# A change to a kernel

A Trainium2 kernel in raw Bass. Each change is traced through the code before it is run; then its result is given, and at the end why.

## The inputs

From the reference program:

~~~python
kernel_name = 'mk_decoder_postln_d1_seqx_r2_d1cd95'
~~~

The reference program's inputs, by name, type and shape:

~~~text
x: float32 [4, 1024, 512]
ctx_1024: float32 [4, 1024, 512]
L0_attn_wq: float32 [512, 1024]
L0_attn_wk: float32 [512, 1024]
L0_attn_wv: float32 [512, 1024]
L0_attn_wo: float32 [1024, 512]
L0_attn_rel_emb: float32 [32, 16]
L0_xattn_Wq: float32 [512, 512]
L0_xattn_bq: float32 [512]
L0_xattn_Wk: float32 [512, 512]
L0_xattn_bk: float32 [512]
L0_xattn_Wv: float32 [512, 512]
L0_xattn_bv: float32 [512]
L0_xattn_Er: float32 [1024, 32]
L0_ffn_Wg: float32 [512, 16]
L0_ffn_bg: float32 [16]
L0_ffn_w1: float32 [16, 512, 512]
L0_ffn_b1: float32 [16, 1]
L0_ffn_w2: float32 [16, 512, 512]
L0_ffn_b2: float32 [16, 1]
L0_ffn_w3: float32 [16, 512, 512]
L0_ffn_b3: float32 [16, 1]
~~~

## The kernel

This version passes the check below. Parts that the changes do not touch are left out, as marked.

~~~python
from contextlib import ExitStack
import numpy as np
import concourse.bass as bass
from concourse import mybir
F32 = mybir.dt.float32
F32R = mybir.dt.float32r
U32 = mybir.dt.uint32
ALU = mybir.AluOpType
ACT = mybir.ActivationFunctionType
AX = mybir.AxisListType
P = 128
S, D = 1024, 512
DC = D // P
ST = S // P
HALF = 512
HEADS = 16
DKV = 64
PAIRS = HEADS // 2
INNER = HEADS * DKV
IC = INNER // P
BUCKETS = 32
LINE = 2 * S
TOEP = 2 * S - P
DH = 32
QUADS = HEADS * DH // P
HPQ = P // DH
VW = DH + 2
LEAD = 6
XSCALE = float(DH) ** -0.5
E, TOPK = 16, 128
EPS = 1e-5
BIG = 3.0e38
EXTRA = 2
WXN = 3 * DC * P + EXTRA
def decoder_layer(nc, x, xT, cT, wqkv, wo, rel, onehot, wx, bv, erT, wg, bg, w1, b1, w2, b2, w3, b3,
                  row_base, ident_in, out):
    B = x.shape[0]
    ROWS = B * E
    with ExitStack() as ctx:
        def dram(name, shape):
            return nc.dram_tensor(name, shape, F32, kind="Internal").ap()
        lines_d = dram("lines_d", [HEADS, LINE])
        rows_d = dram("rows_d", [HEADS, P, LINE])
        skew_d = dram("skew_d", [HPQ * ST, P * S])
        x2_d = dram("x2_d", [B * S, D])
        y_d = dram("y_d", [B * S, D])
        logit_d = dram("logit_d", [B, E, S])
        def sem(name):
            return ctx.enter_context(nc.semaphore(name))
        psum = ctx.enter_context(nc.psum_tensor("psum", [P, 8, HALF], F32))
        SLOT = [psum[:, 0:2, :].rearrange("p a n -> p (a n)"), psum[:, 2:4, :].rearrange("p a n -> p (a n)")]
        PT = [psum[:, 4, :], psum[:, 5, :]]
        OB = [psum[:, 6, :], psum[:, 7, :]]
# ... lines 54 to 73 left out
        scores_ready = sem("scores_ready")
        rel_ready = sem("rel_ready")
        pt_for_act = sem("pt_for_act")
        pt_for_dve = sem("pt_for_dve")
        o_ready = sem("o_ready")
# ... lines 79 to 86 left out
        evac_by_act = sem("evac_by_act")
        evac_by_dve = sem("evac_by_dve")
        y_added = sem("y_added")
        probs_ready = sem("probs_ready")
        pt_by_act = sem("pt_by_act")
        pt_by_dve = sem("pt_by_dve")
        o_free = sem("o_free")
        norm_ready = sem("norm_ready")
        logits_copied = sem("logits_copied")
        max_ready = sem("max_ready")
        var_ready = sem("var_ready")
        root_ready = sem("root_ready")
        rel_copied = sem("rel_copied")
        rel_buf_free = sem("rel_buf_free")
        rel_stored = [sem(f"rel_stored{i}") for i in range(4)]
        skew_loaded = [sem(f"skew_loaded{i}") for i in range(4)]
        skew_free = sem("skew_free")
        masked = sem("masked")
# ... lines 105 to 107 left out
        dve_self = sem("dve_self")
        def sbp(name, shape, dt=F32):
            return ctx.enter_context(nc.sbuf_tensor(name, shape, dt))
# ... lines 111 to 124 left out
        def sb(name, shape, dt=F32):
            return attn.enter_context(nc.sbuf_tensor(name, shape, dt))
# ... lines 127 to 136 left out
        stack = sb("stack", [P, 2 * HPQ, S], F32R)
        vt = sb("vt", [P, ST, 2, P])
        vx = sb("vx", [P, ST, HPQ, VW])
        sc = [sb(f"sc{i}", [P, S]) for i in range(3)]
        nmax = sb("nmax", [P, 4])
        pts = [sb(f"pts{i}", [P, ST, HALF]) for i in range(2)]
        ptx = [pts[i][:, 0:2, :].rearrange("p a n -> p (a n)") for i in range(2)]
        rs = sb("rs", [P, HALF])
        big = sb("big", [P, IC, S])
        relb = [big[:, i, :] for i in range(4)]
        skw = [big[:, 4 + i, :] for i in range(4)]
        er_stack = sb("er_stack", [P, S], F32R)
        bv_sb = sb("bv_sb", [P, D])
        rx = sb("rx", [P, 2])
# ... lines 151 to 154 left out
        HI, LO = (slice(0, DKV), slice(DKV, P)), (slice(DKV, P), slice(0, DKV))
# ... lines 156 to 161 left out
        block = attn.enter_context(nc.Block())
        def width(t):
            return P * (t + 1)
        CONSTS = [(ident[:, :], ident_in), (wg_sb[:, :, :], wg.rearrange("(c p) e -> p c e", p=P)),
                  (bg_sb[:, :], bg.rearrange("(e a) -> e a", a=1)),
                  (bias1[:, :], b1.rearrange("e a -> a e").to_broadcast([P, E])),
                  (bias2[:, :], b2.rearrange("e a -> a e").to_broadcast([P, E])),
# ... lines 169 to 172 left out
        NCONST = 16 * len(CONSTS)
        @block.sync
        def _(sp):
# ... lines 176 to 188 left out
            with sp.Fori(0, B) as b:
# ... lines 190 to 198 left out
                with sp.Fori(0, PAIRS) as hp:
# ... lines 200 to 204 left out
                    for i in range(2):
# ... lines 206 to 208 left out
                        skewed = base[:, P - 1:P - 1 + P * (LINE - 1)].rearrange("a (p n) -> (a p) n", n=LINE - 1)
                        sp.dma_start(table[i][:, :], skewed[:, 0:TOEP]).then_inc(table_loaded[i], 16)
                sp.wait_ge(ct_free, 1)
                sp.sem_inc(ct_free, -1)
                sp.dma_start(ct, cT[bass.ds(b, 1), :, :].rearrange("a p n -> (a p) n")
                             .rearrange("p (c n) -> p c n", c=DC)).then_inc(ct_loaded, 16)
                with sp.Fori(0, QUADS) as qd:
# ... lines 216 to 226 left out
                                             part[DH * h:DH * h + DH, :].bitcast(F32)
                                             ).then_inc(stacked[h], 16)
                    LAG = 3
                    for i in range(HPQ * ST + LAG):
                        if i < HPQ * ST:
                            w = width(i % ST)
                            sp.wait_ge(rel_copied, i + 1)
                            sp.dma_start(skew_d[i, 0:P * w].rearrange("(p n) -> p n", n=w),
                                         relb[i % 4][:, 0:w]).then_inc(rel_stored[i % 4], 16)
                        j = i - LAG
                        if j >= 0:
                            w = width(j % ST)
                            sp.wait_ge(rel_stored[j % 4], 16 * (j // 4 + 1))
                            sp.sem_inc(rel_buf_free, 1)
                            sp.wait_ge(skew_free, j + 1)
                            skewed = skew_d[j, P - 1:P - 1 + P * (w - 1)].rearrange("(p n) -> p n", n=w - 1)
                            src = bass.AP(tensor=skewed.tensor, offset=skewed.offset, ap=[[w - 1, P], [1, w]])
                            sp.dma_start(skw[j % 4][:, 0:w], src).then_inc(skew_loaded[j % 4], 16)
                    sp.sem_inc(rel_copied, -HPQ * ST)
                    sp.sem_inc(skew_free, -HPQ * ST)
                    for i in range(4):
                        sp.sem_inc(rel_stored[i], -16 * (HPQ * ST // 4))
                sp.wait_ge(x2_ready, 1)
                sp.sem_inc(x2_ready, -1)
                for dst in (x2_d, y_d):
# ... lines 252 to 260 left out
        def _(pool):
            pool.memset(vt[:, :, 0, DKV:P], 1.0)
            pool.memset(vt[:, :, 1, 0:DKV], 1.0)
            pool.memset(vx[:, :, :, DH:VW], 1.0).then_inc(ones_set, 1)
            with pool.Fori(0, B) as b:
                with pool.Fori(0, QUADS) as qd:
                    for i in range(HPQ * ST):
                        t = i % ST
                        pool.wait_ge(skew_loaded[i % 4], 16 * (i // 4 + 1))
                        last = skw[i % 4][:, P * t:P * t + P]
                        pool.affine_select(out=last, in_=last, compare_op=ALU.is_ge, fill=-BIG, base=0,
                                           pattern=[[-1, P]], channel_multiplier=1).then_inc(masked, 1)
                    for i in range(4):
                        pool.sem_inc(skew_loaded[i], -16 * (HPQ * ST // 4))
        @block.scalar
        def _(act):
            def exp_tile(k, buf, n):
                act.wait_ge(max_ready, k + 1)
                act.activation(sc[buf][:, 0:n], sc[buf][:, 0:n], ACT.Exp, bias=nmax[:, buf:buf + 1],
                               scale=-1.0).then_inc(probs_ready, 1)
            def root_of_variance():
                act.wait_ge(var_ready, 1)
                act.sem_inc(var_ready, -1)
                act.activation(root[:, :], veps[:, :], ACT.Sqrt).then_inc(root_ready, 1)
            def even_transposes():
                for t in range(0, ST, 2):
                    act.wait_ge(pt_for_act, t // 2 + 1)
                    act.copy(xt[:, :, P * t:P * t + P], PT[0].rearrange("p (c n) -> p c n", c=DC)
                             ).then_inc(pt_by_act, 1)
                act.sem_inc(pt_for_act, -(ST // 2))
            act.wait_ge(line_made, 1)
            act.copy(line_sb, psum[0:HEADS, 0:4, :]).then_inc(line_copied, 1)
            act.sem_inc(rel_buf_free, 4)
            act.wait_ge(const_loaded, NCONST)
            with act.Fori(0, B):
                with act.Fori(0, PAIRS):
# ... lines 297 to 307 left out
                    for h in range(2):
                        ins = act.copy(vt[:, 0:4, h, DKV * h:DKV * h + DKV],
                                       PT[0].rearrange("p (t h d) -> p t h d", t=4, h=2)[:, :, h, :])
                    ins.then_inc(evac_by_act, 1)
                    for k in range(2 * ST + 2):
                        if k >= 2:
                            j = k - 2
                            t = j % 4
                            act.wait_ge(pt_for_act, j + 1)
                            act.copy(pts[j // 4 % 2][:, 0:4, P * t:P * t + P],
                                     PT[0].rearrange("p (c n) -> p c n", c=4)).then_inc(pt_by_act, 1)
                        if k < 2 * ST:
                            exp_tile(k, k % 3, S)
# ... lines 321 to 324 left out
                with act.Fori(0, QUADS):
                    for n, hi in enumerate((q_hi, k_hi)):
                        act.wait_ge(proj_for_act, n + 1)
                        act.activation(hi, SLOT[n], ACT.Identity, bias=wx_sb[:, WXN - 2 + n:WXN - 1 + n]
                                       ).then_inc(hi_ready, 1)
                    act.sem_inc(proj_for_act, -2)
                    def copy_rel(i):
                        w = width(i % ST)
                        act.wait_ge(rel_ready, i + 1)
                        act.wait_ge(rel_buf_free, i + 1)
                        act.copy(relb[i % 4][:, 0:w], SLOT[0][:, 0:w]).then_inc(evac_by_act, 1)
                    for i in range(LEAD):
                        copy_rel(i)
                    for i in range(HPQ * ST):
                        if i + LEAD < HPQ * ST:
                            copy_rel(i + LEAD)
                        exp_tile(i, i % 3, width(i % ST))
                    act.sem_inc(max_ready, -HPQ * ST)
                    act.sem_inc(rel_ready, -HPQ * ST)
                    act.sem_inc(rel_buf_free, -HPQ * ST)
                root_of_variance()
                even_transposes()
        @block.vector
        def _(dve):
            def done(ins):
                ins.then_inc(dve_self, 1)
                dve.wait_ge(dve_self, 1)
                dve.sem_inc(dve_self, -1)
            def normalize_rows():
                for t in range(ST):
                    ins = dve.bn_aggr(mv[:, t, :], stats[:, t, :])
                done(ins)
                dve.tensor_scalar(veps[:, :], mv[:, :, 1], EPS, None, ALU.add).then_inc(var_ready, 1)
                dve.wait_ge(root_ready, 1)
                dve.sem_inc(root_ready, -1)
# ... lines 360 to 364 left out
                for t in range(ST):
                    dve.tensor_scalar(xr[:, t, :], xr[:, t, :], mv[:, t, 0:1], rstd[:, t:t + 1],
                                      ALU.subtract, ALU.mult).then_inc(norm_ready, 1)
            def odd_transposes():
                for t in range(1, ST, 2):
                    dve.wait_ge(pt_for_dve, t // 2 + 1)
                    dve.tensor_copy(xt[:, :, P * t:P * t + P], PT[1].rearrange("p (c n) -> p c n", c=DC)
                                    ).then_inc(pt_by_dve, 1)
                dve.sem_inc(pt_for_dve, -(ST // 2))
            dve.wait_ge(ones_set, 1)
# ... lines 375 to 378 left out
            with dve.Fori(0, B):
                with dve.Fori(0, PAIRS) as hp:
                    dve.wait_ge(hi_ready, 1)
                    for h in range(2):
                        ins = dve.tensor_tensor(q_st[h][LO[h], :], SLOT[0][HI[h], :],
                                                q_st[h][HI[h], :].bitcast(F32), ALU.subtract)
                    ins.then_inc(evac_by_dve, 1)
                    dve.wait_ge(hi_ready, 2)
                    dve.sem_inc(hi_ready, -2)
# ... lines 388 to 398 left out
                    for k in range(2 * ST + 3):
# ... lines 400 to 415 left out
                        if k >= 6 and (k - 6) % 4 == 0:
# ... lines 417 to 419 left out
                            o = OB[g % 2]
                            dve.wait_ge(o_ready, g + 1)
                            done(dve.reciprocal(rs[v0:v0 + DKV, :], o[s0:s0 + DKV, :]))
                            if g % 2 == 1:
                                dve.sem_inc(table_free[h], 1)
                            dst = big[v0:v0 + DKV, bass.ds(hp, 1), HALF * (g % 2):HALF * (g % 2) + HALF]
                            dve.tensor_tensor(dst.rearrange("p a n -> p (a n)"), o[v0:v0 + DKV, :],
                                              rs[v0:v0 + DKV, :], ALU.mult).then_inc(o_free, 1)
                    dve.sem_inc(scores_ready, -2 * ST)
                    dve.sem_inc(pt_for_dve, -2 * ST)
# ... lines 430 to 441 left out
                with dve.Fori(0, QUADS) as qd:
# ... lines 443 to 449 left out
                    for n in range(2):
                        dve.wait_ge(proj_for_dve, 1 + n)
                        for t in range(4):
                            ins = dve.tensor_tensor(
                                vx[:, 4 * n + t, :, 0:DH],
                                PT[n][:, P * t:P * t + P].rearrange("p (h d) -> p h d", h=HPQ),
                                bv_sb[:, bass.ds(qd * P, P)].rearrange("p (h d) -> p h d", h=HPQ), ALU.add)
                        ins.then_inc(evac_by_dve, 1)
                    dve.sem_inc(proj_for_dve, -2)
                    for i in range(HPQ * ST + 2):
                        if i < HPQ * ST:
                            w = width(i % ST)
                            dve.wait_ge(scores_ready, i + 1)
                            dve.wait_ge(masked, i + 1)
                            dve.tensor_tensor_reduce(sc[i % 3][:, 0:w], SLOT[1][:, 0:w], skw[i % 4][:, 0:w], -XSCALE,
                                                     BIG, ALU.add, ALU.min, nmax[:, i % 3:i % 3 + 1]
                                                     ).then_inc(max_ready, 1)
                        if 1 <= i < HPQ * ST + 1:
                            j = i - 1
                            w = width(j % ST)
                            dve.wait_ge(pt_for_dve, j + 1)
                            dve.tensor_copy(ptx[j % 2][:, 0:w], psum[:, 4:6, :].rearrange("p a n -> p (a n)")[:, 0:w]
                                            ).then_inc(pt_by_dve, 1)
                        if i >= 2:
                            j = i - 2
                            h, t = j // ST, j % ST
                            o = OB[j % 2]
                            dve.wait_ge(o_ready, j + 1)
                            done(dve.reciprocal(rx[:, j % 2:j % 2 + 1], o[:, DH:DH + 1]))
                            if i < HPQ * ST:
                                dve.sem_inc(skew_free, 1)
                            cols = xr[:, t, bass.ds(qd * P + DH * h, DH)]
                            dve.scalar_tensor_tensor(out=cols, in0=o[:, 0:DH], scalar=rx[:, j % 2:j % 2 + 1], in1=cols,
                                                     op0=ALU.mult, op1=ALU.add).then_inc(o_free, 1)
                    done(dve.drain())
                    dve.sem_inc(skew_free, 2)
                    dve.sem_inc(scores_ready, -HPQ * ST)
                    dve.sem_inc(masked, -HPQ * ST)
                    dve.sem_inc(pt_for_dve, -HPQ * ST)
                    dve.sem_inc(o_ready, -HPQ * ST)
                for t in range(ST):
                    ins = dve.bn_stats(stats[:, t, :], xr[:, t, :])
                done(ins)
# ... lines 493 to 505 left out
        def _(pe):
            def transpose_rows():
                for t in range(ST):
                    pe.wait_ge(norm_ready, t + 1)
                    if t >= 2:
                        pe.wait_ge(pt_by_dve if t % 2 else pt_by_act, t // 2)
                    for c in range(DC):
                        mm = pe.transpose(PT[t % 2][:, P * c:P * c + P], xr[:, t, P * c:P * c + P], ident[:, :])
                    mm.then_inc(pt_for_dve if t % 2 else pt_for_act, 1)
                pe.wait_ge(pt_by_act, ST // 2)
                pe.wait_ge(pt_by_dve, ST // 2)
                pe.sem_inc(pt_by_act, -(ST // 2))
                pe.sem_inc(pt_by_dve, -(ST // 2))
                pe.sem_inc(norm_ready, -ST)
# ... lines 520 to 526 left out
            with pe.Fori(0, B):
                pe.wait_ge(xt_loaded, 16)
                pe.sem_inc(xt_loaded, -16)
                with pe.Fori(0, PAIRS):
# ... lines 531 to 545 left out
                    for k in range(2 * ST + 3):
# ... lines 547 to 567 left out
                        if 2 <= k < 2 * ST + 2:
                            j = k - 2
                            if j == 0:
                                pe.wait_ge(evac_by_act, 1)
                                pe.sem_inc(evac_by_act, -1)
                                pe.wait_ge(evac_by_dve, 3)
                                pe.sem_inc(evac_by_dve, -3)
                                pe.sem_inc(w_free, 1)
                            pe.wait_ge(probs_ready, j + 1)
                            for half in range(2):
                                if j >= 1:
                                    pe.wait_ge(pt_by_dve if half else pt_by_act, j)
                                for c in range(4):
                                    col = P * (4 * half + c)
                                    mm = pe.transpose(PT[half][:, P * c:P * c + P], sc[j % 3][:, col:col + P],
                                                      ident[:, :])
                                mm.then_inc(pt_for_dve if half else pt_for_act, 1)
                    pe.sem_inc(probs_ready, -2 * ST)
                    pe.sem_inc(pt_by_act, -2 * ST)
                    pe.sem_inc(pt_by_dve, -2 * ST)
                    pe.sem_inc(o_free, -4)
                pe.wait_ge(o_free, 2)
                pe.wait_ge(wo_loaded, 16)
                pe.sem_inc(wo_loaded, -16)
# ... lines 592 to 604 left out
                with pe.Fori(0, QUADS):
                    def project(a, src):
                        for n in range(2):
                            for c in range(DC):
                                mm = pe.matmul(psum[:, 2 * a + n, :], wxw[:, a, c, :],
                                               src[:, c, HALF * n:HALF * n + HALF], start=(c == 0), stop=(c == DC - 1))
                        return mm
                    def relative(i):
                        h, t = i // ST, i % ST
                        w = width(t)
                        if t == 0:
                            pe.wait_ge(q_stacked[h], 64)
                            pe.sem_inc(q_stacked[h], -64)
                        if i >= 1:
                            pe.wait_ge(evac_by_act, i)
                            pe.sem_inc(rel_copied, 1)
                        for n in range(0, w, HALF):
                            m = min(HALF, w - n)
                            mm = pe.matmul(SLOT[0][:, n:n + m], stack[:, h, P * t:P * t + P],
                                           er_stack[:, S - w + n:S - w + n + m], start=True, stop=True)
                        mm.then_inc(rel_ready, 1)
                    pe.wait_ge(wx_loaded, 16)
                    pe.sem_inc(wx_loaded, -16)
                    project(0, xt).then_inc(proj_for_act, 1)
# ... lines 629 to 633 left out
                                mm = pe.matmul(PT[n][:, P * t:P * t + P], ct[:, c, tok:tok + P],
                                               wxw[:, 2, c, :], start=(c == 0), stop=(c == DC - 1))
                        mm.then_inc(proj_for_dve, 1)
                    pe.wait_ge(evac_by_dve, 1)
                    for i in range(LEAD):
                        relative(i)
                    for i in range(HPQ * ST + 2):
                        if i + LEAD < HPQ * ST:
                            relative(i + LEAD)
                        if i + LEAD == HPQ * ST:
                            pe.wait_ge(evac_by_act, HPQ * ST)
                            pe.sem_inc(evac_by_act, -HPQ * ST)
                            pe.sem_inc(rel_copied, 1)
                        if i < HPQ * ST:
                            h, t = i // ST, i % ST
                            w = width(t)
                            if i == 0:
                                pe.wait_ge(evac_by_dve, 4)
                                pe.sem_inc(evac_by_dve, -4)
                                pe.sem_inc(wx_free, 1)
                                pe.sem_inc(wo_free, 1)
                            elif i == 1:
                                pe.wait_ge(probs_ready, 1)
                            else:
                                pe.wait_ge(pt_by_dve, i - 1)
                            if t == 0:
                                pe.wait_ge(k_stacked[h], 64)
                                pe.sem_inc(k_stacked[h], -64)
                            for n in range(0, w, HALF):
                                m = min(HALF, w - n)
                                mm = pe.matmul(SLOT[1][:, n:n + m], stack[:, h, P * t:P * t + P],
                                               stack[:, HPQ + h, n:n + m], start=True, stop=True)
                            mm.then_inc(scores_ready, 1)
                        if i >= 2:
                            j = i - 2
                            pe.wait_ge(pt_by_dve, j + 1)
                            pe.wait_ge(o_free, j + 1)
                            t = j % ST
                            for c in range(t + 1):
                                mm = pe.matmul(OB[j % 2][:, 0:VW], ptx[j % 2][:, P * c:P * c + P],
                                               vx[:, c, j // ST, :], start=(c == 0), stop=(c == t))
                            mm.then_inc(o_ready, 1)
                        if 1 <= i < HPQ * ST + 1:
                            j = i - 1
                            pe.wait_ge(probs_ready, j + 1)
                            if j >= 1:
                                pe.wait_ge(pt_by_dve, j)
                            for c in range(j % ST + 1):
                                mm = pe.transpose(PT[c // 4][:, P * (c % 4):P * (c % 4) + P],
                                                  sc[j % 3][:, P * c:P * c + P], ident[:, :])
                            mm.then_inc(pt_for_dve, 1)
                    pe.sem_inc(probs_ready, -HPQ * ST)
                    pe.sem_inc(pt_by_dve, -HPQ * ST)
                    pe.sem_inc(o_free, -HPQ * ST)
                transpose_rows()
                pe.wait_ge(o_free, 2)
                for n in range(2):
                    for c in range(DC):
# ... lines 692 to 699 left out
        def sf(name, shape, dt=F32):
            return ffn.enter_context(nc.sbuf_tensor(name, shape, dt))
# ... lines 702 to 724 left out
        BANK = [psum[:, i, :] for i in range(8)]
# ... lines 726 to 748 left out
        def store_rows(sp, b):
            sp.wait_ge(fin_ready, b + 1)
            sp.dma_start(out[b].rearrange("(t p) d -> p t d", p=P), fin[b % 2][:, :, :]
                         ).then_inc(fin_stored[b % 2], 16)
        @block2.sync
        def _(sp):
            sp.dma_start(pr[:, :], logit_d.rearrange("b e n -> (b e) n")).then_inc(lg_loaded, 16)
            for n in range(2):
                sp.sem_inc(we_free[n], 1)
            with sp.Fori(0, E) as e:
                for n, w in enumerate((w1, w2, w3)):
                    sp.wait_ge(we_free[n], 1)
                    sp.sem_inc(we_free[n], -1)
                    sp.dma_start(w_e[n][:, :, :], w[bass.ds(e, 1), :, :].rearrange("a (c p) n -> p (a c) n", p=P)
                                 ).then_inc(we_loaded[n], 16)
            sp.wait_ge(experts_done, 1)
            for b in range(B):
                if b >= 2:
                    sp.wait_ge(fin_stored[b % 2], 16 * (b // 2))
                sp.dma_start(fin[b % 2][:, :, :], y_d[b * S:b * S + S, :].rearrange("(t p) d -> p t d", p=P)
                             ).then_inc(fin_loaded[b % 2], 16)
                if b >= 1:
                    store_rows(sp, b - 1)
            store_rows(sp, B - 1)
            for i in range(min(2, B)):
                sp.wait_ge(fin_stored[i], 16 * ((B + 1 - i) // 2))
        @block2.gpsimd
        def _(pool):
            def gather(e):
                pool.tensor_copy(idx_g[:, :], rows[:, :, bass.ds(e, 1)].rearrange("p b a -> p (b a)")
                                 ).then_inc(idx_copied, 1)
                pool.wait_ge(idx_copied, 1)
                pool.sem_inc(idx_copied, -1)
                for b in range(B):
                    pool.indirect_dma_start(tok[:, b, :], None, x2_d,
                                            bass.IndirectOffsetOnAxis(ap=idx_g[:, b:b + 1], axis=0)
                                            ).then_inc(gathered[b], 16)
            pool.wait_ge(picks_done, 1)
            gather(0)
            pool.sem_inc(oute_free, 1)
            with pool.Fori(0, E) as e:
                pool.wait_ge(tok_free, 1)
                pool.sem_inc(tok_free, -1)
                pool.tensor_copy(idx_s[:, :], idx_g[:, :]).then_inc(idx_copied, 1)
                pool.wait_ge(idx_copied, 1)
                pool.sem_inc(idx_copied, -1)
                gather(e + 1)
                pool.wait_ge(oute_ready, 1)
                pool.sem_inc(oute_ready, -1)
                for b in range(B):
                    pool.indirect_dma_start(y_d, bass.IndirectOffsetOnAxis(ap=idx_s[:, b:b + 1], axis=0),
                                            oute[:, b, :], None, compute_op=ALU.add).then_inc(scattered[b], 16)
                for b in range(B):
                    pool.wait_ge(scattered[b], 16 * (e + 1))
                pool.sem_inc(oute_free, 1)
            for b in range(B):
                pool.wait_ge(gathered[b], 16 * (E + 1))
            pool.sem_inc(experts_done, 1)
        @block2.scalar
        def _(act):
            act.wait_ge(row_max_ready, 1)
            act.activation(pr[:, :], pr[:, :], ACT.Exp, bias=rmax[:, :], accum_out=rsum[:, :]
                           ).then_inc(row_exp_ready, 1)
            for b in range(B):
                act.wait_ge(fin_var, b + 1)
                act.activation(froot[:, b % 2, :], fve[:, b % 2, :], ACT.Sqrt).then_inc(fin_root, 1)
        @block2.vector
        def _(dve):
            def done(ins):
                ins.then_inc(dve_self, 1)
                dve.wait_ge(dve_self, 1)
                dve.sem_inc(dve_self, -1)
# ... lines 821 to 841 left out
            NT = B * P
# ... lines 843 to 884 left out
        def _(pe):
            pe.wait_ge(picked, 1)
            pe.transpose(BANK[0][:, 0:ROWS], row_no[:, :], ident[0:ROWS, 0:ROWS])
            pe.transpose(BANK[1][:, 0:ROWS], top[:, :], ident[0:ROWS, 0:ROWS]).then_inc(picks_turned, 1)
            NT = B * P
            with pe.Fori(0, E) as e:
                for b in range(B):
                    pe.wait_ge(gathered[b], 16 * (e + 1))
                for c in range(DC):
                    pe.wait_ge(bank_empty, c + 1)
                    for b in range(B):
                        mm = pe.transpose(BANK[c][:, P * b:P * b + P], tok[:, b, P * c:P * c + P], ident[:, :])
                    mm.then_inc(bank_full, 1)
                for layer in range(2):
                    src = (tokT, hid[0])[layer]
                    for o in range(DC):
                        pe.wait_ge(bank_empty, DC * (layer + 1) + o + 1)
                        if o == 0:
                            pe.wait_ge(bank_empty, 8 + DC * (layer + 1))
                            pe.wait_ge(we_loaded[layer], 16)
                            pe.sem_inc(we_loaded[layer], -16)
                            pe.sem_inc((tok_free, we_free[0])[layer], 1)
                        for c in range(DC):
                            mm = pe.matmul(BANK[4 * (1 - layer) + o][:, 0:NT], w_e[layer][:, c, P * o:P * o + P],
                                           src[:, c, :], start=(c == 0), stop=(c == DC - 1))
                        mm.then_inc(bank_full, 1)
                    if layer == 0:
                        pe.sem_inc(we_free[2], 1)
                pe.wait_ge(bank_empty, 8 + 3 * DC)
                pe.sem_inc(we_free[1], 1)
                pe.wait_ge(we_loaded[2], 16)
                pe.sem_inc(we_loaded[2], -16)
                for b in range(B):
                    for c in range(DC):
                        mm = pe.matmul(BANK[4 + b], hid[1][:, c, P * b:P * b + P], w_e[2][:, c, :],
                                       start=(c == 0), stop=(c == DC - 1))
                    mm.then_inc(bank_full, 1)
                pe.sem_inc(bank_empty, -(3 * DC + B))
        ffn.close()
_BUCKETS, _FAR = 32, 128
def _bucket_of_distance():
    rel = np.arange(-(S - 1), S + 1)
    n, half = np.abs(rel), _BUCKETS // 2
    exact = half // 2
    far = exact + (np.log(np.maximum(n, 1).astype(np.float32) / np.float32(exact))
                   / np.float32(np.log(_FAR / exact)) * np.float32(half - exact)).astype(np.int32)
    bucket = (rel > 0) * half + np.where(n < exact, n, np.minimum(far, half - 1))
    return (np.arange(_BUCKETS)[:, None] == bucket[None, :]).astype(np.float32)
def kernel(**inputs):
# ... lines 934 to 937 left out
    def columns(t):
        return t.reshape(nb, S, DC, P).transpose(0, 3, 2, 1).reshape(nb, P, DC * S)
    def chunks(w, groups):
        return w.reshape(DC, P, groups, P).transpose(2, 1, 0, 3)
# ... lines 942 to 953 left out
    for name, v in arrays.items():
        v = np.ascontiguousarray(v)
        feeds[f"{name}_dram"] = v
        aps[name] = nc.dram_tensor(f"{name}_dram", v.shape, mybir.dt.from_np(v.dtype), kind="ExternalInput").ap()
    out = nc.dram_tensor("out_dram", (nb, S, D), F32, kind="ExternalOutput").ap()
# ... lines 959 to 962 left out
~~~

## The check

Each version is built for the chip and then run in the instruction-level simulator with its race detector on. The run must end, and the outputs must be finite and agree with the reference within bounds. A version can fail by a data race, a semaphore race, a deadlock, NaN or inf, wrong values, a read of memory that it has not written, or a refusal by the build. The simulator fills memory that was never written with NaN and refuses most reads of bytes that still belong to an earlier tile. The race detector takes semaphore waits and drains, with what follows from them, as order. Queue order serves between TensorE's matmuls and transposes, except in the row-tile case below; on another engine it does not order a compute instruction's write after an earlier compute instruction's read, whatever the distance. It also counts as data races, when nothing orders them, two engines on one PSUM bank and 32-partition quadrant, reads included; two matmuls from different row tiles of one tiling mode into one bank and quadrant; and two Pool instructions in which different Q7 cores both read or both write the same 16 partitions, the cores being counted from each operand's start partition. A wait on an engine's compute instruction covers its earlier compute instructions. Most reads of SBUF or PSUM bytes last written under another tensor's name are refused, padding included.

## Change 1, to the kernel above

~~~diff
--- before.py
+++ after.py
@@ -25,7 +25,8 @@
 QUADS = HEADS * DH // P
 HPQ = P // DH
 VW = DH + 2
-LEAD = 6
+XT = HPQ * ST
+LEAD = 7
 XSCALE = float(DH) ** -0.5
 E, TOPK = 16, 128
 EPS = 1e-5
@@ -41,7 +42,7 @@
             return nc.dram_tensor(name, shape, F32, kind="Internal").ap()
         lines_d = dram("lines_d", [HEADS, LINE])
         rows_d = dram("rows_d", [HEADS, P, LINE])
-        skew_d = dram("skew_d", [HPQ * ST, P * S])
+        skew_d = dram("skew_d", [XT, P * S])
         x2_d = dram("x2_d", [B * S, D])
         y_d = dram("y_d", [B * S, D])
         logit_d = dram("logit_d", [B, E, S])
@@ -162,6 +163,9 @@
         block = attn.enter_context(nc.Block())
         def width(t):
             return P * (t + 1)
+        def wide_before(i):
+            return (ST - 4) * (i // ST) + max(0, i % ST - 4)
+        OX, REL = OB[0][:, 0:VW], OB[1]
         CONSTS = [(ident[:, :], ident_in), (wg_sb[:, :, :], wg.rearrange("(c p) e -> p c e", p=P)),
                   (bg_sb[:, :], bg.rearrange("(e a) -> e a", a=1)),
                   (bias1[:, :], b1.rearrange("e a -> a e").to_broadcast([P, E])),
@@ -227,8 +231,8 @@
                                              part[DH * h:DH * h + DH, :].bitcast(F32)
                                              ).then_inc(stacked[h], 16)
                     LAG = 3
-                    for i in range(HPQ * ST + LAG):
-                        if i < HPQ * ST:
+                    for i in range(XT + LAG):
+                        if i < XT:
                             w = width(i % ST)
                             sp.wait_ge(rel_copied, i + 1)
                             sp.dma_start(skew_d[i, 0:P * w].rearrange("(p n) -> p n", n=w),
@@ -242,10 +246,10 @@
                             skewed = skew_d[j, P - 1:P - 1 + P * (w - 1)].rearrange("(p n) -> p n", n=w - 1)
                             src = bass.AP(tensor=skewed.tensor, offset=skewed.offset, ap=[[w - 1, P], [1, w]])
                             sp.dma_start(skw[j % 4][:, 0:w], src).then_inc(skew_loaded[j % 4], 16)
-                    sp.sem_inc(rel_copied, -HPQ * ST)
-                    sp.sem_inc(skew_free, -HPQ * ST)
+                    sp.sem_inc(rel_copied, -XT)
+                    sp.sem_inc(skew_free, -XT)
                     for i in range(4):
-                        sp.sem_inc(rel_stored[i], -16 * (HPQ * ST // 4))
+                        sp.sem_inc(rel_stored[i], -16 * (XT // 4))
                 sp.wait_ge(x2_ready, 1)
                 sp.sem_inc(x2_ready, -1)
                 for dst in (x2_d, y_d):
@@ -264,18 +268,20 @@
             pool.memset(vx[:, :, :, DH:VW], 1.0).then_inc(ones_set, 1)
             with pool.Fori(0, B) as b:
                 with pool.Fori(0, QUADS) as qd:
-                    for i in range(HPQ * ST):
+                    for i in range(XT):
                         t = i % ST
                         pool.wait_ge(skew_loaded[i % 4], 16 * (i // 4 + 1))
                         last = skw[i % 4][:, P * t:P * t + P]
                         pool.affine_select(out=last, in_=last, compare_op=ALU.is_ge, fill=-BIG, base=0,
                                            pattern=[[-1, P]], channel_multiplier=1).then_inc(masked, 1)
                     for i in range(4):
-                        pool.sem_inc(skew_loaded[i], -16 * (HPQ * ST // 4))
+                        pool.sem_inc(skew_loaded[i], -16 * (XT // 4))
         @block.scalar
         def _(act):
-            def exp_tile(k, buf, n):
+            def exp_tile(k, buf, n, skewed=False):
                 act.wait_ge(max_ready, k + 1)
+                if skewed:
+                    act.sem_inc(skew_free, 1)
                 act.activation(sc[buf][:, 0:n], sc[buf][:, 0:n], ACT.Exp, bias=nmax[:, buf:buf + 1],
                                scale=-1.0).then_inc(probs_ready, 1)
             def root_of_variance():
@@ -328,20 +334,31 @@
                         act.activation(hi, SLOT[n], ACT.Identity, bias=wx_sb[:, WXN - 2 + n:WXN - 1 + n]
                                        ).then_inc(hi_ready, 1)
                     act.sem_inc(proj_for_act, -2)
-                    def copy_rel(i):
-                        w = width(i % ST)
-                        act.wait_ge(rel_ready, i + 1)
-                        act.wait_ge(rel_buf_free, i + 1)
-                        act.copy(relb[i % 4][:, 0:w], SLOT[0][:, 0:w]).then_inc(evac_by_act, 1)
+                    def copy_rel(i, n):
+                        m = min(HALF, width(i % ST) - n)
+                        if i >= XT or m <= 0:
+                            return
+                        act.wait_ge(rel_ready, i + wide_before(i) + n // HALF + 1)
+                        if n == 0:
+                            act.wait_ge(rel_buf_free, i + 1)
+                        act.copy(relb[i % 4][:, n:n + m], REL[:, 0:m]).then_inc(evac_by_act, 1)
                     for i in range(LEAD):
-                        copy_rel(i)
-                    for i in range(HPQ * ST):
-                        if i + LEAD < HPQ * ST:
-                            copy_rel(i + LEAD)
-                        exp_tile(i, i % 3, width(i % ST))
-                    act.sem_inc(max_ready, -HPQ * ST)
-                    act.sem_inc(rel_ready, -HPQ * ST)
-                    act.sem_inc(rel_buf_free, -HPQ * ST)
+                        copy_rel(i, 0)
+                        copy_rel(i, HALF)
+                    for i in range(XT + 2):
+                        copy_rel(i + LEAD, 0)
+                        copy_rel(i + LEAD, HALF)
+                        j = i - 2
+                        if j >= 0 and j % ST >= 4:
+                            w = width(j % ST)
+                            act.wait_ge(pt_for_act, wide_before(j) + 1)
+                            act.copy(ptx[j % 2][:, HALF:w], PT[1][:, 0:w - HALF]).then_inc(pt_by_act, 1)
+                        if i < XT:
+                            exp_tile(i, i % 3, width(i % ST), skewed=True)
+                    act.sem_inc(max_ready, -XT)
+                    act.sem_inc(pt_for_act, -wide_before(XT))
+                    act.sem_inc(rel_ready, -(XT + wide_before(XT)))
+                    act.sem_inc(rel_buf_free, -XT)
                 root_of_variance()
                 even_transposes()
         @block.vector
@@ -456,37 +473,32 @@
                                 bv_sb[:, bass.ds(qd * P, P)].rearrange("p (h d) -> p h d", h=HPQ), ALU.add)
                         ins.then_inc(evac_by_dve, 1)
                     dve.sem_inc(proj_for_dve, -2)
-                    for i in range(HPQ * ST + 2):
-                        if i < HPQ * ST:
+                    for i in range(XT + 3):
+                        if i < XT:
                             w = width(i % ST)
                             dve.wait_ge(scores_ready, i + 1)
                             dve.wait_ge(masked, i + 1)
-                            dve.tensor_tensor_reduce(sc[i % 3][:, 0:w], SLOT[1][:, 0:w], skw[i % 4][:, 0:w], -XSCALE,
-                                                     BIG, ALU.add, ALU.min, nmax[:, i % 3:i % 3 + 1]
+                            dve.tensor_tensor_reduce(sc[i % 3][:, 0:w], SLOT[i % 2][:, 0:w], skw[i % 4][:, 0:w],
+                                                     -XSCALE, BIG, ALU.add, ALU.min, nmax[:, i % 3:i % 3 + 1]
                                                      ).then_inc(max_ready, 1)
-                        if 1 <= i < HPQ * ST + 1:
-                            j = i - 1
-                            w = width(j % ST)
+                        if 2 <= i < XT + 2:
+                            j = i - 2
+                            w = min(HALF, width(j % ST))
                             dve.wait_ge(pt_for_dve, j + 1)
-                            dve.tensor_copy(ptx[j % 2][:, 0:w], psum[:, 4:6, :].rearrange("p a n -> p (a n)")[:, 0:w]
-                                            ).then_inc(pt_by_dve, 1)
-                        if i >= 2:
-                            j = i - 2
+                            dve.tensor_copy(ptx[j % 2][:, 0:w], PT[0][:, 0:w]).then_inc(pt_by_dve, 1)
+                        if i >= 3:
+                            j = i - 3
                             h, t = j // ST, j % ST
-                            o = OB[j % 2]
                             dve.wait_ge(o_ready, j + 1)
-                            done(dve.reciprocal(rx[:, j % 2:j % 2 + 1], o[:, DH:DH + 1]))
-                            if i < HPQ * ST:
-                                dve.sem_inc(skew_free, 1)
+                            done(dve.reciprocal(rx[:, j % 2:j % 2 + 1], OX[:, DH:DH + 1]))
                             cols = xr[:, t, bass.ds(qd * P + DH * h, DH)]
-                            dve.scalar_tensor_tensor(out=cols, in0=o[:, 0:DH], scalar=rx[:, j % 2:j % 2 + 1], in1=cols,
-                                                     op0=ALU.mult, op1=ALU.add).then_inc(o_free, 1)
+                            dve.scalar_tensor_tensor(out=cols, in0=OX[:, 0:DH], scalar=rx[:, j % 2:j % 2 + 1],
+                                                     in1=cols, op0=ALU.mult, op1=ALU.add).then_inc(o_free, 1)
                     done(dve.drain())
-                    dve.sem_inc(skew_free, 2)
-                    dve.sem_inc(scores_ready, -HPQ * ST)
-                    dve.sem_inc(masked, -HPQ * ST)
-                    dve.sem_inc(pt_for_dve, -HPQ * ST)
-                    dve.sem_inc(o_ready, -HPQ * ST)
+                    dve.sem_inc(scores_ready, -XT)
+                    dve.sem_inc(masked, -XT)
+                    dve.sem_inc(pt_for_dve, -XT)
+                    dve.sem_inc(o_ready, -XT)
                 for t in range(ST):
                     ins = dve.bn_stats(stats[:, t, :], xr[:, t, :])
                 done(ins)
@@ -609,20 +621,21 @@
                                 mm = pe.matmul(psum[:, 2 * a + n, :], wxw[:, a, c, :],
                                                src[:, c, HALF * n:HALF * n + HALF], start=(c == 0), stop=(c == DC - 1))
                         return mm
-                    def relative(i):
+                    def relative(i, n):
+                        if i >= XT or n >= width(i % ST):
+                            return
                         h, t = i // ST, i % ST
-                        w = width(t)
+                        w, chunk = width(t), i + wide_before(i) + n // HALF
                         if t == 0:
                             pe.wait_ge(q_stacked[h], 64)
                             pe.sem_inc(q_stacked[h], -64)
-                        if i >= 1:
-                            pe.wait_ge(evac_by_act, i)
+                        if chunk >= 1:
+                            pe.wait_ge(evac_by_act, chunk)
+                        if i >= 1 and n == 0:
                             pe.sem_inc(rel_copied, 1)
-                        for n in range(0, w, HALF):
-                            m = min(HALF, w - n)
-                            mm = pe.matmul(SLOT[0][:, n:n + m], stack[:, h, P * t:P * t + P],
-                                           er_stack[:, S - w + n:S - w + n + m], start=True, stop=True)
-                        mm.then_inc(rel_ready, 1)
+                        m = min(HALF, w - n)
+                        pe.matmul(REL[:, 0:m], stack[:, h, P * t:P * t + P], er_stack[:, S - w + n:S - w + n + m],
+                                  start=True, stop=True).then_inc(rel_ready, 1)
                     pe.wait_ge(wx_loaded, 16)
                     pe.sem_inc(wx_loaded, -16)
                     project(0, xt).then_inc(proj_for_act, 1)
@@ -634,17 +647,16 @@
                                 mm = pe.matmul(PT[n][:, P * t:P * t + P], ct[:, c, tok:tok + P],
                                                wxw[:, 2, c, :], start=(c == 0), stop=(c == DC - 1))
                         mm.then_inc(proj_for_dve, 1)
-                    pe.wait_ge(evac_by_dve, 1)
                     for i in range(LEAD):
-                        relative(i)
-                    for i in range(HPQ * ST + 2):
-                        if i + LEAD < HPQ * ST:
-                            relative(i + LEAD)
-                        if i + LEAD == HPQ * ST:
-                            pe.wait_ge(evac_by_act, HPQ * ST)
-                            pe.sem_inc(evac_by_act, -HPQ * ST)
+                        relative(i, 0)
+                        relative(i, HALF)
+                    for i in range(XT + 3):
+                        relative(i + LEAD, 0)
+                        if i + LEAD == XT:
+                            pe.wait_ge(evac_by_act, XT + wide_before(XT))
+                            pe.sem_inc(evac_by_act, -(XT + wide_before(XT)))
                             pe.sem_inc(rel_copied, 1)
-                        if i < HPQ * ST:
+                        if i < XT:
                             h, t = i // ST, i % ST
                             w = width(t)
                             if i == 0:
@@ -652,39 +664,49 @@
                                 pe.sem_inc(evac_by_dve, -4)
                                 pe.sem_inc(wx_free, 1)
                                 pe.sem_inc(wo_free, 1)
-                            elif i == 1:
-                                pe.wait_ge(probs_ready, 1)
-                            else:
-                                pe.wait_ge(pt_by_dve, i - 1)
+                            if 2 <= i < 4:
+                                pe.wait_ge(probs_ready, i - 1)
                             if t == 0:
                                 pe.wait_ge(k_stacked[h], 64)
                                 pe.sem_inc(k_stacked[h], -64)
                             for n in range(0, w, HALF):
                                 m = min(HALF, w - n)
-                                mm = pe.matmul(SLOT[1][:, n:n + m], stack[:, h, P * t:P * t + P],
+                                mm = pe.matmul(SLOT[i % 2][:, n:n + m], stack[:, h, P * t:P * t + P],
                                                stack[:, HPQ + h, n:n + m], start=True, stop=True)
                             mm.then_inc(scores_ready, 1)
-                        if i >= 2:
-                            j = i - 2
+                        relative(i + LEAD, HALF)
+                        if i >= 3:
+                            j = i - 3
+                            t = j % ST
                             pe.wait_ge(pt_by_dve, j + 1)
-                            pe.wait_ge(o_free, j + 1)
-                            t = j % ST
+                            if t >= 4:
+                                pe.wait_ge(pt_by_act, wide_before(j) + 1)
+                            if j >= 1:
+                                pe.wait_ge(o_free, j + 2)
                             for c in range(t + 1):
-                                mm = pe.matmul(OB[j % 2][:, 0:VW], ptx[j % 2][:, P * c:P * c + P],
+                                mm = pe.matmul(OX, ptx[j % 2][:, P * c:P * c + P],
                                                vx[:, c, j // ST, :], start=(c == 0), stop=(c == t))
                             mm.then_inc(o_ready, 1)
-                        if 1 <= i < HPQ * ST + 1:
-                            j = i - 1
+                        if 2 <= i < XT + 2:
+                            j = i - 2
+                            t = j % ST
                             pe.wait_ge(probs_ready, j + 1)
                             if j >= 1:
                                 pe.wait_ge(pt_by_dve, j)
-                            for c in range(j % ST + 1):
+                            for c in range(t + 1):
+                                if c == 4 and wide_before(j) >= 1:
+                                    pe.wait_ge(pt_by_act, wide_before(j))
                                 mm = pe.transpose(PT[c // 4][:, P * (c % 4):P * (c % 4) + P],
                                                   sc[j % 3][:, P * c:P * c + P], ident[:, :])
-                            mm.then_inc(pt_for_dve, 1)
-                    pe.sem_inc(probs_ready, -HPQ * ST)
-                    pe.sem_inc(pt_by_dve, -HPQ * ST)
-                    pe.sem_inc(o_free, -HPQ * ST)
+                                if c == min(t, 3):
+                                    mm.then_inc(pt_for_dve, 1)
+                            if t >= 4:
+                                mm.then_inc(pt_for_act, 1)
+                    pe.sem_inc(probs_ready, -XT)
+                    pe.sem_inc(pt_by_dve, -XT)
+                    pe.sem_inc(pt_by_act, -wide_before(XT))
+                    pe.wait_ge(o_free, XT + 2)
+                    pe.sem_inc(o_free, -XT)
                 transpose_rows()
                 pe.wait_ge(o_free, 2)
                 for n in range(2):
~~~

### Trace

1. Hunks in order.
- Constants: `XT` = 32, `LEAD` 6→7; `skew_d` keeps its shape.
- `wide_before`, `OX` (bank 6, 34 columns) and `REL` (bank 7) are new names.
- SP and Pool: renaming only.
- `exp_tile`: gains an ACT increment of `skew_free`.
- ACT: `copy_rel` goes by 512-column chunk out of `REL`. ACT also copies `PT[1]` to the upper half of `ptx`, using `pt_for_act`/`pt_by_act`.
- DVE: scores come from `SLOT[i % 2]`, only `PT[0]` is copied, output trails by 3 from one bank `OX`, and the `skew_free` increments are gone.
- PE: chunked `relative`, `evac_by_dve` ≥ 1 removed, alternating score slots, transposes at lag 2, output at lag 3, and an end wait `o_free` ≥ XT + 2.

2. Chunk numbering. `wide_before(i)` should count earlier tiles wider than 512, which are t = 4..7. i=4 gives 0, i=5 gives 1, i=8 gives 4, i=31 gives 12+3 = 15, i=32 gives 16. Total chunks are 48. ACT waits `rel_ready` ≥ chunk+1, and PE waits `evac_by_act` ≥ chunk before rewriting `REL`. Tile 4: chunk 4 is n=0, chunk 5 is n=512, and tile 5 starts at 5+1 = 6. At i=25 `relative(32, 0)` returns, PE waits for 48 and subtracts 48. Increments of `rel_copied`: 31 from `if i >= 1 and n == 0`, plus 1, make 32. Each follows a wait for every chunk of the preceding tile, so SP stores only complete rows.

3. Is bank 7 free at the first `REL` write of a quad, with `evac_by_dve` ≥ 1 gone? `relative(0, 0)` has t == 0 and runs `pe.wait_ge(q_stacked[h], 64)` first. Those DMAs carry q pieces made in this quad; the lines that issue them are partly left out. The ACT part follows its earlier copies. Within a batch, the old quad's ACT reads of `REL` were all waited for by the 48. Across the pair phase, `pe.wait_ge(o_free, 2)` covers the DVE reads. The wo projection's banks (lines 592 to 604) are left out, so nothing can be said of them directly; the q_lo piece, if among the four DMAs, also puts DVE past that phase. No fault is visible.

4. Score slots. Score i writes `SLOT[i % 2]`, last read by reduce i−2. For i=0 and 1, `evac_by_dve` ≥ 4 at i == 0 covers the q and k evacuations. For i=2, `probs_ready` ≥ 1 means exp 0, hence reduce 0; i=3 waits for 2, hence reduce 1. For i=4 no wait stands beside the score; is reduce 2 done? PE iteration 3 ran `pe.wait_ge(pt_by_dve, j + 1)` with j=0, so DVE copy 0 is done. That copy sits in DVE iteration 2, after reduce 2, and a wait covers an engine's earlier instructions. For general i, iteration i−1 waited `pt_by_dve` ≥ i−3, which is copy i−4 in DVE iteration i−2, after reduce i−2. The slot is free exactly when needed.

5. `sc` and `nmax`, three deep. Reduce i overwrites `sc[i % 3]` from tile i−3. DVE waits `scores_ready` ≥ i+1. PE issues score i after the transposes of i−3 (iteration i−1), and those waited `probs_ready` ≥ i−2, so exp i−3 is done too. Both buffers are ordered.

6. Transpose banks. PE waits `pt_by_dve` ≥ j before `PT[0]`, and at c == 4 waits `pt_by_act` ≥ `wide_before(j)` before `PT[1]`. For j=4 that is 0 and the guard skips it; the earlier content was the v projection, covered by `evac_by_dve` ≥ 4. j=12: `wide_before` = 4 and ACT has copied tiles 4..7. DVE reads bank 4 only after the increment at c == min(t, 3), while PE writes bank 5: different banks, which the Trainium skill's PSUM page says do not collide.

7. `ptx`, two deep. Copy j overwrites what output matmul j−2 read. Both DVE and ACT wait on transposes j (PE iteration j+2). In that iteration the output matmul of j−1 is issued earlier, so j−2 has finished. The halves written by DVE (0:512) and ACT (512:w) are disjoint, and output j waits both counters when t ≥ 4: j=31 needs `pt_by_act` ≥ 16, the full count.

8. Single `OX`. `o_free` starts at 2. Output j waits ≥ j+2, so j frees have happened and tile j−1 has been read. `rx[:, j % 2]` rewritten at j was read by the multiply-add of j−2; `o_ready` ≥ j+1 follows from that `o_free` wait. At the end PE waits 34 and subtracts 32, leaving 2 for the later `pe.wait_ge(o_free, 2)`.

9. `skew_free` moved to ACT. Does a load overwrite `skw` under a reader? ACT increments after `max_ready` ≥ k+1, so reduce k has read `skw[k % 4]`, and `masked` put Pool before it. SP load j waits j+1; with the initial 4 (line left out, implied by the four buffers) that means reduce j−4 is done. Increments per quad are 32 against −32. All come from one in-order engine, and the first follows DVE's reduce, so a threshold always belongs to the same increment.

10. Deadlock with `LEAD` 7 and chunks. Prologue: `copy_rel(6, 0)` needs `rel_buf_free` ≥ 7, that is 3 SP increments, j=2 in SP iteration 5, which needs `rel_copied` ≥ 6. `relative(6, 0)` supplies it, and it waits only for tile 5's copies. ACT iteration 0: tile 7 needs j=3, SP iteration 6, `rel_copied` ≥ 7 from `relative(7, 0)`; SP passes j=0..2 on the initial 4.
Middle, i=10: `relative(17, HALF)` returns (t=1). At i=13, `relative(20, HALF)` waits for `copy_rel(20, 0)` in ACT iteration 13, which follows exp 12. That needs score 12, already issued, and reduce 12. `rel_buf_free` ≥ 21 needs SP past `skew_free` ≥ 16, thus 12 ACT increments; exp 12 made 13. One increment to spare.
ACT's copy j=i−2 waits on PE iteration i's transposes. Those need exp i−2, copies i−3 and DVE iteration i−1, all earlier. Last: ACT i=33 takes j=31 from PE iteration 33. DVE and PE end at 34 with output 31. No cycle closes.

11. Counter resets. After the last quad ACT subtracts 16 from `pt_for_act` before `root_of_variance`; PE's next increments need `norm_ready`, after that root; between quads they need `probs_ready` from the next quad's exps, which follow the subtraction. `pt_by_act` −16 follows the wait for 16. `rel_ready` −48 precedes the next q_hi, which `q_stacked` needs before the next increment. `scores_ready` for the next quad needs `evac_by_dve` ≥ 4 from DVE, after its resets. `skew_d` rows are rewritten only after SP's own later `skew_free` waits cover their load.

12. Operands. The reduce has one PSUM input and one SBUF input. ACT reads PSUM and writes fp32 SBUF. Each `REL` chunk is at most 512 columns, one bank. `er_stack[:, S - w + n:...]` ends at S for the last chunk. All are legal.

13. Weighing. No fault was found on the printed lines. The riskiest new access is score i into `SLOT[i % 2]` with no adjacent wait for i ≥ 4; iteration i−1's `pe.wait_ge(pt_by_dve, j + 1)` closes it. What remains is bank 7's use in the left-out wo lines. The forecast is a pass.

Verdict before the run: it passes the check (chance of passing: 86 in 100).

### Result

The version passed the check.

## Why change 1 passed

A near version failed with a data race:

~~~text
PsumBankConflict: PSUM bank conflict (core 0): DVE READ(psum) and the earlier PE WRITE(psum) both use PSUM bank 6, partitions 0-31, and nothing orders them: the earlier instruction is PE instruction #2352 and engine DVE is only synchronized with PE instructions through #2350.
Prior Instruction I-2453 :  PE Matmult out=[dt.float32@psum_set+3200:[[4096, 128], [1, 34]]] in=[dt.float32@vx_set+136:[[1088, 128], [1, 34]], dt.float32@pts1_set+128:[[4096, 128], [1, 128]]] start_tensor_calc=False stop_tensor_calc=True tile_size=(128, 128) tile_position=(0, 0)  update:S[o_ready]++1
[cut]
~~~

From that version to this one (the hunks that bear on the fault; 2 others are left out):

~~~diff
--- before.py
+++ after.py
@@ -166,6 +166,5 @@
         def wide_before(i):
             return (ST - 4) * (i // ST) + max(0, i % ST - 4)
-        OX = [psum[:, 6, P * i:P * i + VW] for i in range(4)]
-        REL = OB[1]
+        OX, REL = OB[0][:, 0:VW], OB[1]
         CONSTS = [(ident[:, :], ident_in), (wg_sb[:, :, :], wg.rearrange("(c p) e -> p c e", p=P)),
                   (bg_sb[:, :], bg.rearrange("(e a) -> e a", a=1)),
@@ -483,7 +482,4 @@
                                                      -XSCALE, BIG, ALU.add, ALU.min, nmax[:, i % 3:i % 3 + 1]
                                                      ).then_inc(max_ready, 1)
-                        if i >= 4:
-                            dve.wait_ge(o_ready, i - 3)
-                            dve.reciprocal(rx[:, i % 2:i % 2 + 1], OX[i % 4][:, DH:DH + 1]).then_inc(dve_self, 1)
                         if 2 <= i < XT + 2:
                             j = i - 2
@@ -491,11 +487,11 @@
                             dve.wait_ge(pt_for_dve, j + 1)
                             dve.tensor_copy(ptx[j % 2][:, 0:w], PT[0][:, 0:w]).then_inc(pt_by_dve, 1)
-                        if i >= 4:
-                            j = i - 4
+                        if i >= 3:
+                            j = i - 3
                             h, t = j // ST, j % ST
-                            dve.wait_ge(dve_self, 1)
-                            dve.sem_inc(dve_self, -1)
+                            dve.wait_ge(o_ready, j + 1)
+                            done(dve.reciprocal(rx[:, j % 2:j % 2 + 1], OX[:, DH:DH + 1]))
                             cols = xr[:, t, bass.ds(qd * P + DH * h, DH)]
-                            dve.scalar_tensor_tensor(out=cols, in0=OX[i % 4][:, 0:DH], scalar=rx[:, i % 2:i % 2 + 1],
+                            dve.scalar_tensor_tensor(out=cols, in0=OX[:, 0:DH], scalar=rx[:, j % 2:j % 2 + 1],
                                                      in1=cols, op0=ALU.mult, op1=ALU.add).then_inc(o_free, 1)
                     done(dve.drain())
@@ -686,8 +682,8 @@
                             if t >= 4:
                                 pe.wait_ge(pt_by_act, wide_before(j) + 1)
-                            if j >= 2:
-                                pe.wait_ge(o_free, j - 1)
+                            if j >= 1:
+                                pe.wait_ge(o_free, j + 2)
                             for c in range(t + 1):
-                                mm = pe.matmul(OX[j % 4], ptx[j % 2][:, P * c:P * c + P],
+                                mm = pe.matmul(OX, ptx[j % 2][:, P * c:P * c + P],
                                                vx[:, c, j // ST, :], start=(c == 0), stop=(c == t))
                             mm.then_inc(o_ready, 1)
~~~

The easiest place to break is bank 6, which holds every `OX` result. PE writes output j there while DVE may still be reading an earlier result.

The passing version uses one slice, `OX, REL = OB[0][:, 0:VW], OB[1]`, and before output j ≥ 1 runs `pe.wait_ge(o_free, j + 2)`. The first `o_free` increments are not printed; the waits imply a start of 2. Then j frees are required, so the multiply-add of tile j−1 has finished its read. DVE in turn reads only after `dve.wait_ge(o_ready, j + 1)`, so the two engines alternate on the bank.

The near version kept four slices in the same bank with `pe.wait_ge(o_free, j - 1)`. That protects the slice's bytes (tile j−4) but not the bank.

Its message shows a write at psum+3200, which is bank 6 (from 3072) plus 128, so slice 1. `vx_set+136` and `pts1_set+128` give chunk c=1 of head 0. With `stop_tensor_calc=True` at c=1 it is the last matmul of tile 1. No `o_free` wait stands before it, since the near version's wait begins at `if j >= 2`. The DVE read is cut off; likely it is tile 0's, in slice 0.

The deciding rule, bank × quadrant rather than address, is in the message, the check and the PSUM page, which reports an error on trn2 for disjoint columns too.

The trace in hindsight. Step 8 decided it: the single `OX` with `o_free` ≥ j+2 means j frees, so "tile j−1 has been read". It argued reuse of the result and did not state the bank rule, but the same wait closes both.

The recounts hold: 48 chunks, 31 + 1 increments of `rel_copied`, 12 needed against 13 made of `skew_free`, and 34 at the end.

Step 13 called the score slots riskiest; the near run failed on bank 6 instead. Steps 8 and 9 assumed starting counts of 2 and 4 from left-out lines. Step 3 rested on the left-out wo lines and the partly left-out stacking. The pass settles those doubts for this simulator run only.

To carry over. When a change puts several result slices into one PSUM bank or loosens the wait before a TensorE write there, check that the wait covers every other engine's read of that bank and quadrant, not just of the reused slice.
